# A change to a kernel

A Trainium2 kernel in raw Bass. Each change is traced through the code before it is run; then its result is given, and at the end why.

## The inputs

From the reference program:

~~~python
kernel_name = 'mk_seq_postln_d1_jaxref_r8_3449e5'
~~~

The reference program's inputs, by name, type and shape:

~~~text
L0_attn_x: float32 [2, 1024, 256]
L0_attn_Wq: float32 [256, 256]
L0_attn_Wk: float32 [256, 64]
L0_attn_Wv: float32 [256, 64]
L0_attn_Wo: float32 [256, 256]
L0_ffn_router_w: float32 [8, 256]
L0_ffn_gate_up_proj: float32 [8, 256, 1024]
L0_ffn_down_proj: float32 [8, 512, 256]
L0_ffn_shared_gate_w: float32 [256, 512]
L0_ffn_shared_up_w: float32 [256, 512]
L0_ffn_shared_down_w: float32 [512, 256]
~~~

## The kernel

This version passes the check below. Parts that the changes do not touch are left out, as marked.

~~~python
import concourse.bass as bass
from concourse import mybir
from contextlib import ExitStack
F32 = mybir.dt.float32
BF16 = mybir.dt.bfloat16
I32 = mybir.dt.int32
ALU = mybir.AluOpType
ACT = mybir.ActivationFunctionType
AX = mybir.AxisListType
P = 128
B, T, C = 2, 1024, 256
NTOK = B * T
NH, NG, D = 16, 4, 16
HG = NH // NG
NU = B * NG
E, H, I = 8, 256, 512
KC = C // P
NT = NTOK // P
CH = 512
NCH = NTOK // CH
TPC = CH // P
FC = I // P
NQ = T // P
M_ROWS, AL_ROWS = 3, 4
ROW0 = M_ROWS + AL_ROWS
Q_PART = (0, 0, 0, 1, 1, 2)
K_PART = (0, 1, 2, 0, 1, 0)
K_RUNS = ((0, 3), (3, 2), (5, 1))
TH0 = ROW0 + D * len(Q_PART)
SUBS = 32
TH = NQ * (P // SUBS - 1)
KROWS = TH0 + TH
assert KROWS <= P
SCALE = float(D) ** -0.5
EPS = 1e-5
MT = NTOK // P + E - 1
NZ = 4
VW = D + 1
VP = 32
STEP = 3
LOOPS = (NU - 2) // STEP
assert LOOPS * STEP == NU - 2
CF_ID, CF_SEL, CF_IOTA, CF_LE, CF_THR = 0, 128, 256, 264, 328
CF_J = CF_THR + NT
CF_TOK = CF_J + MT
CF_N = CF_TOK + NT
CB_ID, CB_MQK, CB_TRI, CB_ONE = 0, 128, 256, 384
CB_N = 512
def row_max_tiles():
    tiles = []
    for qi in range(NQ):
        w = min(qi + 1, 4) * P
        heads = [[0, 1, 2, 3]] if qi == 0 else [[0, 1], [2], [3]] if qi == 1 else [[h] for h in range(HG)]
        tiles += [(qi, hs[0], len(hs), 0, w, False) for hs in heads]
        if qi >= 4:
            w = (qi - 3) * P
            per = max(1, 4 * P // w) if w != 3 * P else 1
            tiles += [(qi, h, per, 4 * P, w, True) for h in range(0, HG, per)]
    return tiles
def prob_group(s):
    tiles = []
    for j in range(4):
        if s <= j:
            tiles.append((j, 0, j, s, s == 0, s == j))
        else:
            qi, i, at = NQ - 1 - j, s - j - 1, NQ - 2 - 2 * j
            kb = i if i < at else qi if i == at else i - 1
            tiles.append((j, 1, qi, kb, i == 0, s == GROUPS - 1))
    return sorted(tiles, key=lambda tile: tile[2] != tile[3])
def first_tiles(n):
    lots, i = len(JOBS) - FIRST_A, n - FIRST_A
    return range(i * (NA - 1) // lots, (i + 1) * (NA - 1) // lots)
JOBS = [(c, k) for c in (0, 1) for k in (0, 2)] + [(0, 1), (1, 1)] + [(c, k) for c in (2, 3) for k in (0, 2)] + [
    (2, 1), (3, 1)]
NJ = len(JOBS)
UNIT0_JOBS = 4
FIRST_A = 8
A_TILES = row_max_tiles()
NA = len(A_TILES) + 1
GROUPS = 9
SB = 3
LEAD, AHEAD = 2, 14
LONG, SHORT = "SMSMSMWMSM", "SMSMSMWMS"
ORDER = (SHORT, LONG) * 4 + (SHORT,)
assert NA % 2 == 0 and GROUPS % STEP == 0 and sum(o.count("M") for o in ORDER) == NA
def max_index(u, t, last=False):
    if t == NA - 1:
        return u * NA + NA - 1 if last else (u + 1) * NA + LEAD - 1
    if isinstance(u, int) and u == 0:
        return t
    return u * NA + (t - 1 if t < LEAD else t)
def max_stream(u):
    own = [(u, t) for t in range(NA - 1)]
    if u == 0:
        return own
    return own[:LEAD] + [(u - 1, NA - 1)] + own[LEAD:] + ([(u, NA - 1)] if u == NU - 1 else [])
def layer(nc, x_d, xT_d, wq_d, wk_d, wv_d, wo_d, rt_d, gu_d, dn_d, sg_d, su_d, sd_d, cf_d, cb_d, al_d, one_d, zero_d, thq_d, thk_d,
          out_d):
    with ExitStack() as ctx:
        def sb(name, shape, dt=F32):
            return ctx.enter_context(nc.sbuf_tensor(name, shape, dt))
        def sem(name):
            return ctx.enter_context(nc.semaphore(name))
        qparts_d = nc.dram_tensor("qparts", [3, NU * HG * D, T], BF16, kind="Internal").ap()
        kparts_d = nc.dram_tensor("kparts", [3, NU * D, T], BF16, kind="Internal").ap()
        yT_d = nc.dram_tensor("yT", [2, 4, VP, B * NH, P], F32, kind="Internal").ap()
        rden_d = nc.dram_tensor("rden", [B, 2, 4, NH, P], F32, kind="Internal").ap()
        xs_d = nc.dram_tensor("xs", [MT * P, C + 1], F32, kind="Internal").ap()
        acc_d = nc.dram_tensor("acc", [NTOK + NZ, C], F32, kind="Internal").ap()
        ps = ctx.enter_context(nc.psum_tensor("ps", [P, 8, 512], F32))
# ... lines 111 to 113 left out
        Q6 = [qk16[:, i * HG * T:(i + 1) * HG * T].rearrange("p (h t) -> p h t", h=HG) for i in range(STEP)]
        k_at = STEP * HG * T
        K6 = [qk16[:, k_at + i * T:k_at + (i + 1) * T] for i in range(STEP)]
# ... lines 117 to 121 left out
        probs = sb("probs", [P, 3 * 4, 512])
# ... lines 123 to 134 left out
        cb = sb("cb", [P, CB_N], BF16)
# ... lines 136 to 150 left out
        xsT = [tmp[:, 3584 + i * 256:3584 + (i + 1) * 256].rearrange("p (k t) -> p k t", k=KC) for i in range(2)]
        z = [rows[:, i, 0:C] for i in range(NZ)]
        mx0 = sb("mx0", [P, HG, NQ])
        mx1 = sb("mx1", [P, HG, 4])
        mrest = sb("mrest", [P, HG * NQ])
        mparts = sb("mparts", [P, 3, HG * NQ], BF16)
        mrow = sb("mrow", [3 * HG * NQ, P], BF16)
# ... lines 158 to 162 left out
        lg = sb("lg", [P, NT, E])
        top = sb("top", [P, NT])
        eq = sb("eq", [P, NT, E])
        first = sb("first", [P, NT])
        oh = sb("oh", [P, NT, E])
        oh16 = sb("oh16", [P, NT, E], BF16)
        score = sb("score", [P, NT])
# ... lines 170 to 177 left out
        after = sb("after", [P, MT, E])
# ... lines 179 to 186 left out
        def hidden_part(c, f):
            return hT0 if f == 0 and c % 2 else hT[:, f, :]
        id16 = cb[:, CB_ID:CB_ID + P]
        mask_qk = cb[:, CB_MQK:CB_MQK + P]
        tri = cb[:, CB_TRI:CB_TRI + P]
        ones = cb[:, CB_ONE:CB_ONE + P]
        s_wq, s_w0, s_x, s_wo, s_wsh, s_wgu, s_wdn = (
# ... lines 194 to 200 left out
        s_vinit, s_vs = sem("s_vinit"), sem("s_vs")
        s_aps, s_amax, s_split, s_mparts, s_mrow = (
            sem(n) for n in ("s_aps", "s_amax", "s_split", "s_mparts", "s_mrow"))
        s_st, s_exp, s_mask, s_pv, s_yev = (sem(n) for n in ("s_st", "s_exp", "s_mask", "s_pv", "s_yev"))
        s_yst = [sem(f"s_yst{i}") for i in range(2)]
        s_den, s_rd, s_rds = sem("s_den"), sem("s_rd"), sem("s_rds")
        s_ch = [sem(f"s_ch{i}") for i in range(NCH)]
# ... lines 208 to 222 left out
        S_QK = 16 * (2 + len(Q_PART) + len(K_RUNS))
        def a_bank(u, t):
            if u == 0 and t < NA - 1:
                return t % 3
            return (0, 1, 7)[max_index(u, t, u == NU - 1) % 3]
        block = ctx.enter_context(nc.Block())
        @block.sync
        def _(sp):
            def wait_for(sem, value):
                sp.wait_ge(sem, value)
                sp.sem_inc(s_seen, 1)
            def load_unit(u, i):
                load_unit_head(u, i)
                load_unit_q(u, i)
                load_unit_k(u, i)
            def load_unit_head(u, i):
                sp.dma_start(Q6[i][0:M_ROWS, :, :].rearrange("p h t -> p (h t)"), zero_d).then_inc(s_qk[i], 16)
                sp.dma_start(K6[i][M_ROWS:ROW0, :], al_d[bass.ds(u * AL_ROWS, AL_ROWS), :]).then_inc(s_qk[i], 16)
            def load_unit_q(u, i):
                for s, part in enumerate(Q_PART):
                    r = ROW0 + s * D
                    sp.dma_start(Q6[i][r:r + D, :, :], qparts_d[part, bass.ds(u * HG * D, HG * D), :]
                                 .rearrange("(h d) t -> d h t", h=HG)).then_inc(s_qk[i], 16)
            def load_unit_k(u, i):
                for s, n in K_RUNS:
                    r = ROW0 + s * D
                    sp.dma_start(K6[i][r:r + n * D, :], kparts_d[0:n, bass.ds(u * D, D), :]).then_inc(s_qk[i], 16)
            def store_y(u, bank):
                wait_for(s_yev, u * 2 + (bank + 1 + 2))
                sp.dma_start(yT_d[bank].rearrange("j d h t -> (j d) h t")[:, bass.ds(u * HG, HG), :],
                             yU[:, bank, :].rearrange("p (h t) -> p h t", h=HG)).then_inc(s_yst[bank], 16)
            def max_rows(u, i, last=False):
                sp.wait_ge(s_amax, max_index(u, NA - 1, last) + 1)
                n = HG * NQ
                for p in range(3):
                    sp.dma_start(Q6[i][p:p + 1, :, :].rearrange("o h t -> o (h t)")
                                 .rearrange("o (a b) -> o a b", a=n),
                                 mrow[p * n:(p + 1) * n, :]).then_inc(s_mrow, 16)
            def load_den(b):
                sp.dma_start(den[:, b * P:(b + 1) * P],
                             yT_d[:, :, D, b * NH:(b + 1) * NH, :].rearrange("a j h t -> (a j) h t")
                             ).then_inc(s_den, 16)
            def store_rden(b):
                sp.wait_ge(s_rd, b + 1)
                sp.dma_start(rden_d[b].rearrange("a j h t -> (a j h) t"),
                             den[:, b * P:(b + 1) * P]).then_inc(s_rds, 16)
                sp.wait_ge(s_rds, 16 * (b + 1))
            def load_yT(c):
                b, n = c // 2, D // KC
                for kc in range(KC):
                    for j in range(TPC):
                        sp.dma_start(yTc[c % 3][:, kc, j * P:(j + 1) * P],
                                     yT_d[c % 2, j, kc * n:(kc + 1) * n, b * NH:(b + 1) * NH, :]
                                     ).then_inc(s_ch[c], 16)
            def load_rden(c):
                sp.dma_start(rdc[c % 2].rearrange("h (j t) -> h j t", j=TPC),
                             rden_d[c // 2, c % 2].rearrange("j h t -> h j t")).then_inc(s_ch[c], 16)
            def step(u, k, last=False, more=True):
                if more:
                    sp.wait_ge(s_pv, u * GROUPS + 3)
                    load_unit(u + 2, (k + 2) % STEP)
                store_y(u, 0)
                if not last:
                    max_rows(u + 1, (k + 1) % STEP, isinstance(u, int) and u == NU - 2)
                store_y(u, 1)
            def load_x(c):
                sp.dma_start(xTc[:, c], xT_d[:, c * CH:(c + 1) * CH].rearrange("(k p) t -> p k t", p=P)
                             ).then_inc(s_xT[c], 16)
# ... lines 291 to 354 left out
            def load_tile(j, k):
                sp.dma_start(xs[k], xs_d[bass.ds(j * P, P), :]).then_inc(s_xs[k], 16)
# ... lines 357 to 373 left out
        def _(pe):
# ... lines 375 to 386 left out
            def values(c):
                pe.wait_ge(s_vT, c + 1)
                if c >= 1:
                    pe.wait_ge(s_vev, c)
                for t in range(TPC):
                    mm = pe.transpose(ps[:, 3, t * NG * D:(t + 1) * NG * D], vT[:, t * P:(t + 1) * P],
                                      cf[NG * D:P, CF_ID + NG * D:CF_ID + P])
                mm.then_inc(s_vps, 1)
            def max_tile(u, k, t):
                bank = a_bank(u, t)
                i = max_index(u, t, u == NU - 1)
                if i >= 3:
                    pe.wait_ge(s_amax, i - 2)
                if t == NA - 1:
                    pe.wait_ge(s_mparts, u + 1)
                    pe.transpose(ps[0:3 * HG * NQ, bank, 0:P // 2].bitcast(BF16),
                                 mparts[:, :, :].rearrange("p a b -> p (a b)"), id16).then_inc(s_aps, 1)
                    return
                qi, h0, nh, k0, w, _ = A_TILES[t]
                diag = qi * P - k0
                for i in range(nh):
                    q = Q6[k][0:KROWS, h0 + i, qi * P:(qi + 1) * P]
                    o = ps[:, bank, i * w:(i + 1) * w]
                    masked = diag < w
                    mm = pe.matmul(o, q, K6[k][0:KROWS, k0:k0 + w], start=True, stop=not masked)
                    if masked:
                        mm = pe.matmul(o[:, diag:diag + P], id16, mask_qk, start=False, stop=True)
                mm.then_inc(s_aps, 1)
            def score(u, s, p):
                k, i = u % STEP, u * (4 * GROUPS) + 4 * s + p
                _, _, qi, kb, _, _ = prob_group(s)[p]
                if s == 0 and p == 0:
                    pe.wait_ge(s_mrow, u * 48 + 48)
                    pe.wait_ge(s_vs, u + 1)
                pe.wait_ge(s_exp, i + 1)
                o = ps[:, 4 + i % SB, :]
                pe.matmul(o, K6[k][0:KROWS, kb * P:(kb + 1) * P], Q6[k][0:KROWS, :, qi * P:(qi + 1) * P],
                          start=True, stop=True).then_inc(s_st, 1)
            def weigh(u, s):
                pe.wait_ge(s_exp, u * (4 * GROUPS) + 4 * s + 4 + SB)
                if s <= 1:
                    pe.wait_ge(s_yev, u * 2 + s + 1)
                if s < GROUPS - 1:
                    pe.wait_ge(s_mask, u * (GROUPS - 1) + s + 1)
                for p, (j, bank, _, kb, begins, ends) in enumerate(prob_group(s)):
                    mm = pe.matmul(ps[32 * j:32 * j + VP, 2 + bank, :], Vs[:, u % STEP, kb, :],
                                   probs[:, 4 * (s % 3) + p, :], start=begins, stop=ends, skip_group_check=True)
                mm.then_inc(s_pv, 1)
            def some(todo, n):
                for v, t in todo[:n]:
                    if t == 0:
                        pe.wait_ge(s_qk[v % STEP], S_QK * (v // STEP + 1))
                    max_tile(v, v % STEP, t)
                del todo[:n]
            def step(u):
                todo = max_stream(u + 1)[AHEAD:] if u + 1 < NU else []
                if u + 2 < NU:
                    todo += max_stream(u + 2)[:AHEAD]
                for s in range(1, GROUPS + 1):
                    at = 0
                    for c in ORDER[s - 1]:
                        if c == "M":
                            some(todo, 1)
                        elif c == "W":
                            weigh(u, s - 1)
                        elif s < GROUPS or u + 1 < NU:
                            score(u + s // GROUPS, s % GROUPS, at)
                            at += 1
                assert not todo
# ... lines 456 to 474 left out
            def spread(c):
                pe.wait_ge(s_ch[c], 16 * (KC * TPC + 1))
                if c >= 2:
                    pe.wait_ge(s_yn, c - 1)
                pe.matmul(ps[:, c % 2, :], sel, rdc[c % 2], start=True, stop=True).then_inc(s_rb, 1)
# ... lines 480 to 506 left out
            def gate_up(n):
                c, f = n // FC, n % FC
                if n >= 2:
                    pe.wait_ge(s_h, n - 1)
                for w, bank, done in ((wsg, 0, s_g), (wsu, 1, s_u)):
                    for kc in range(KC):
                        mm = pe.matmul(ps[:, bank + 2 * (n % 2), :], w[:, kc, f * P:(f + 1) * P],
                                       x1T[:, kc, c * CH:(c + 1) * CH], start=kc == 0, stop=kc == KC - 1)
                    mm.then_inc(done, 1)
# ... lines 516 to 525 left out
            def rows_T(j):
                k = j % 2
                pe.wait_ge(s_xs[k], (j // 2 + 1) * 16)
                if j >= 1:
                    pe.wait_ge(s_ete, j)
                for kc in range(KC):
                    mm = pe.transpose(ps[:, 6, kc * P:(kc + 1) * P], xs[k][:, kc * P:(kc + 1) * P], idf)
                mm.then_inc(s_et, 1)
# ... lines 534 to 586 left out
            def hidden_T(j):
                k = j % 2
                pe.wait_ge(s_eh, j + 1)
                if j >= 2:
                    pe.wait_ge(s_ehe, j - 1)
                for f in range(FC):
                    mm = pe.transpose(ps[:, 4 + k, f * P:(f + 1) * P], eh[k][:, f * P:(f + 1) * P], idf)
                mm.then_inc(s_eht, 1)
            def expert_down(j):
                pe.wait_ge(s_ehe, j + 1)
                if j >= 1:
                    pe.wait_ge(s_z, j)
                for f in range(FC):
                    mm = pe.matmul(ps[:, 7, 0:H], ehT[j % 2][:, f, :],
                                   wdn[:, bass.ds(experts[j] * (FC * H) + f * H, H)],
                                   start=f == 0, stop=f == FC - 1)
                mm.then_inc(s_ed, 1)
# ... lines 604 to 615 left out
        def _(act):
            def put_values(c):
                act.wait_ge(s_vps, c + 1)
                b = c // 2
                for t in range(TPC):
                    kb = (c % 2) * TPC + t
                    ins = act.activation(V_all[:, b * NG:(b + 1) * NG, kb, 0:D],
                                         ps[:, 3, t * NG * D:(t + 1) * NG * D].rearrange("p (g d) -> p g d", g=NG),
                                         ACT.Copy)
                ins.then_inc(s_vev, 1)
            later_loads = [(x_all[:], x_d, s_x), (wo[:], wo_d, s_wo), (rt[:], rt_d, s_wo), (wsg[:], sg_d, s_wsh),
                           (wsu[:], su_d, s_wsh), (wsd[:], sd_d, s_wsh)]
            for n in range(NJ):
                c, k = JOBS[n]
                m = P if k < 2 else NG * D
                act.wait_ge(s_prj, n + 1)
                if n >= 3:
                    act.wait_ge(s_pw[n % 3], 16 * (n // 3))
                act.activation(parts0[n % 3][0:m, 0, :], ps[0:m, 4 + n % 4, :], ACT.Copy).then_inc(s_ph, 1)
                i = 2 * (n - FIRST_A - 1)
                for dst, src, done in later_loads[i:i + 2] if i >= 0 else []:
                    act.dma_start(dst, src.rearrange("(k p) n -> p k n", p=P)).then_inc(done, 16)
                if k == 2:
                    if c >= 1:
                        act.wait_ge(s_vps, c)
                    act.activation(vT, ps[NG * D:P, 4 + n % 4, :], ACT.Copy).then_inc(s_vT, 1)
                if n and JOBS[n - 1][1] == 2:
                    put_values(JOBS[n - 1][0])
            def weights(u, s):
                for p in range(4):
                    act.wait_ge(s_st, u * (4 * GROUPS) + 4 * s + p + 1)
                    if p == 0:
                        act.wait_ge(s_pv, u * GROUPS + s + 1)
                    act.activation(probs[:, 4 * (s % 3) + p, :], ps[:, 4 + (4 * s + p) % SB, :], ACT.Exp, scale=SCALE
                                   ).then_inc(s_exp, 1)
            def step(u, last=False):
                for s in range(1, GROUPS):
                    weights(u, s)
                    if s == 4:
                        act.wait_ge(s_pv, u * GROUPS + 4 + 3)
                        act.wait_ge(s_yst[0], u * 16 + 16)
                        act.activation(yU[:, 0, :], ps[:, 2, :], ACT.Copy).then_inc(s_yev, 1)
                if not last:
                    weights(u + 1, 0)
                act.wait_ge(s_pv, u * GROUPS + GROUPS + 3)
                act.wait_ge(s_yst[1], u * 16 + 16)
                act.activation(yU[:, 1, :], ps[:, 3, :], ACT.Copy).then_inc(s_yev, 1)
            weights(0, 0)
            with act.Fori(0, LOOPS, 1) as it:
                for k in range(STEP):
                    step(it * STEP + k)
            for u in range(LOOPS * STEP, NU):
                step(u, last=u == NU - 1)
            for c in range(NCH):
                for kc in range(KC):
                    act.wait_ge(s_tp, KC * c + kc + 1)
                    act.activation(x1T[:, kc, c * CH:(c + 1) * CH], ps[:, 4 + kc, :], ACT.Copy).then_inc(s_x1T, 1)
            act.wait_ge(s_rt, 2)
            act.activation(score[:], top[:], ACT.Exp, scale=-1.0).then_inc(s_ez, 1)
            for n in range(NCH * FC):
                act.wait_ge(s_g, n + 1)
# ... lines 677 to 679 left out
            def rows_T(j):
                k = j % 2
                act.wait_ge(s_et, j + 1)
                if j >= 2:
                    act.wait_ge(s_eu, j - 1)
                act.activation(xsT[k].rearrange("p k t -> p (k t)"), ps[:, 6, 0:C], ACT.Copy).then_inc(s_ete, 1)
                act.activation(tok[:, j:j + 1], xs[k][:, C:C + 1], ACT.Copy).then_inc(s_tok, 1)
            def silu(j):
                k = j % 2
                act.wait_ge(s_eg, j + 1)
                if j >= 2:
                    act.wait_ge(s_eh, j - 1)
                act.activation(esG[k], ps[:, 2 * k, :], ACT.Silu).then_inc(s_es, 1)
            def hidden_T(j):
                k = j % 2
                act.wait_ge(s_eht, j + 1)
                if j >= 2:
                    act.wait_ge(s_ed, j - 1)
                act.activation(ehT[k].rearrange("p f t -> p (f t)"), ps[:, 4 + k, :], ACT.Copy).then_inc(s_ehe, 1)
# ... lines 699 to 707 left out
        @block.vector
        def _(dve):
            def reduce_tile(u, t):
                qi, h0, nh, k0, w, second = A_TILES[t]
                dve.wait_ge(s_aps, max_index(u, t) + 1)
                o = mx1[:, h0:h0 + nh, qi - 4] if second else mx0[:, h0:h0 + nh, qi]
                dve.tensor_reduce(o, ps[:, a_bank(u, t), 0:nh * w].rearrange("p (h w) -> p h w", h=nh), AX.X,
                                  ALU.max).then_inc(s_amax, 1)
            for n in range(NJ):
                m = P if JOBS[n][1] < 2 else NG * D
# ... lines 718 to 722 left out
                dve.wait_ge(s_pr, n + 1)
                dve.tensor_copy(md, rest).then_inc(s_pm, 1)
                if n >= FIRST_A:
                    for t in first_tiles(n):
                        reduce_tile(0, t)
            dve.wait_ge(s_vev, NCH)
            dve.memset(credit[:, 0:1], 0.0).then_inc(s_exp, SB)
            dve.memset(credit[:, 1:2], 0.0).then_inc(s_pv, 3)
            dve.memset(credit[:, 2:3], 0.0).then_inc(s_yev, 2)
            dve.memset(credit[:, 3:4], 0.0).then_inc(s_yst[0], 16)
            dve.memset(credit[:, 4:5], 0.0).then_inc(s_yst[1], 16)
            def split_max(u):
                dve.wait_ge(s_amax, max_index(u, NA - 2) + 1)
                dve.tensor_tensor(mx0[:, :, 4:NQ], mx0[:, :, 4:NQ], mx1[:], ALU.max).then_inc(s_split, 1)
                dve.wait_ge(s_split, u * 4 + 1)
                m = mx0[:, :, :].rearrange("p h q -> p (h q)")
                dve.tensor_scalar(mparts[:, 0, :], m, -1.0, None, ALU.mult).then_inc(s_split, 1)
                dve.wait_ge(s_split, u * 4 + 2)
                dve.scalar_tensor_tensor(mrest[:], m, -1.0, mparts[:, 0, :], ALU.mult, ALU.subtract
                                         ).then_inc(s_split, 1)
                dve.wait_ge(s_split, u * 4 + 3)
                dve.tensor_copy(mparts[:, 1, :], mrest[:]).then_inc(s_split, 1)
                dve.wait_ge(s_split, u * 4 + 4)
                dve.tensor_tensor(mparts[:, 2, :], mrest[:], mparts[:, 1, :], ALU.subtract).then_inc(s_mparts, 1)
            def turned_max(u):
                dve.wait_ge(s_aps, max_index(u, NA - 1, u == NU - 1) + 1)
                if u > 0:
                    dve.wait_ge(s_mrow, u * 48)
                dve.tensor_copy(mrow[:], ps[0:3 * HG * NQ, a_bank(u, NA - 1), 0:P // 2].bitcast(BF16)
                                ).then_inc(s_amax, 1)
            split_max(0)
            for u in range(1, NU):
                for v, t in max_stream(u):
                    if t == NA - 1:
                        turned_max(v)
                    else:
                        reduce_tile(v, t)
                        if t == NA - 2:
                            split_max(v)
            def invert(b):
                dve.wait_ge(s_den, 16 * (b + 1))
                dve.reciprocal(den[:, b * P:(b + 1) * P], den[:, b * P:(b + 1) * P]).then_inc(s_rd, 1)
            invert(0)
            def normalise(c):
                dve.wait_ge(s_rb, c + 1)
                dve.tensor_tensor(yTc[c % 3], yTc[c % 3], ps[:, c % 2:c % 2 + 1, :].broadcast_to([P, KC, CH]), ALU.mult
                                  ).then_inc(s_yn, 1)
            def residual(c):
                for n in range(c * TPC, (c + 1) * TPC):
                    dve.wait_ge(s_op, n + 1)
                    dve.tensor_tensor(x_all[:, n, :], ps[:, 2 + n % 2, 0:C], x_all[:, n, :], ALU.add).then_inc(s_res, 1)
                    dve.wait_ge(s_res, n + 1)
                    dve.bn_stats(bst[:, n, :], x_all[:, n, :]).then_inc(s_bn, 1)
                for i, n in enumerate(range(c * TPC, (c + 1) * TPC)):
                    dve.wait_ge(s_bn, 2 * TPC * c + i + 1)
                    dve.bn_aggr(mv[:, n, :], bst[:, n, :]).then_inc(s_bn, 1)
            def scale_rows(c):
                for n in range(c * TPC, (c + 1) * TPC):
                    ins = dve.tensor_scalar(x_all[:, n, :], x_all[:, n, :], mv[:, n, 0:1], rstd[:, n:n + 1],
                                            ALU.subtract, ALU.mult)
                return ins
# ... lines 784 to 796 left out
            def chain(ins):
                count[0] += 1
                ins.then_inc(s_rt, 1)
                dve.wait_ge(s_rt, count[0])
            def over_e(ap):
                return ap.rearrange("p (n o) -> p n o", o=1).broadcast_to([P, NT, E])
# ... lines 803 to 814 left out
            def hidden(n):
                c, f = n // FC, n % FC
                dve.wait_ge(s_sg, n + 1)
                dve.wait_ge(s_u, n + 1)
                if f == 0 and c >= 2:
                    dve.wait_ge(s_dn, TPC * (c - 1))
                elif f >= 1 and c >= 1:
                    dve.wait_ge(s_dn, TPC * c)
                dve.tensor_tensor(hidden_part(c, f), sG[n % 2], ps[:, 2 * (n % 2) + 1, :], ALU.mult).then_inc(s_h, 1)
# ... lines 824 to 859 left out
            def hidden_rows(j):
                k = j % 2
                dve.wait_ge(s_es, j + 1)
                dve.wait_ge(s_eu, j + 1)
                if j >= 2:
                    dve.wait_ge(s_eht, j - 1)
                dve.tensor_tensor(eh[k], esG[k], ps[:, 2 * k + 1, :], ALU.mult).then_inc(s_eh, 1)
            def add_rows(j):
                k = j % NZ
                dve.wait_ge(s_ed, j + 1)
                dve.wait_ge(s_zin[k], (j // NZ + 1) * 16)
                dve.tensor_tensor(z[k], ps[:, 7, 0:H], z[k], ALU.add).then_inc(s_z, 1)
                dve.wait_ge(s_z, j + 1)
                dve.bn_stats(zst[k][:], z[k]).then_inc(s_zst, 1)
                dve.wait_ge(s_zst, j + 1)
                dve.bn_aggr(zmv[k][:], zst[k][:]).then_inc(s_zmv, 1)
            def finish(j):
                k = j % NZ
                dve.wait_ge(s_zmv, j + 1)
                dve.wait_ge(s_zrs, 2 * j + 2)
                dve.tensor_scalar(z[k], z[k], zmv[k][:, 0:1], zrs[k][:], ALU.subtract, ALU.mult).then_inc(s_fin, 1)
# ... lines 881 to 889 left out
        def _(pool):
            pool.memset(V_all[:, :, :, D:VW], 1.0).then_inc(s_vinit, 1)
            pool.memset(Vs[:], 0.0).then_inc(s_vinit, 1)
            pool.memset(rows[:, :, 0:C], 0.0).then_inc(s_zero, 1)
            for i in range(NZ):
                pool.memset(rows[:, i::NZ, C:C + 1], float(NTOK + i)).then_inc(s_zero, 1)
            pool.memset(half[:], -0.5).then_inc(s_half, 1)
            for n in range(NJ):
                m = P if JOBS[n][1] < 2 else NG * D
                pool.wait_ge(s_pm, n + 1)
                pool.tensor_tensor(parts0[n % 3][0:m, 2, :], rest0[n % 3][0:m, :], parts0[n % 3][0:m, 1, :],
                                   ALU.subtract).then_inc(s_pl, 1)
            pool.wait_ge(s_vinit, 2)
            pool.wait_ge(s_vev, NCH)
            def values(u, k):
                pool.tensor_copy(Vs[:, k, :, 0:VW], V_all[:, bass.ds(u, 1), :, :].rearrange("p o n d -> p (o n) d")
                                 ).then_inc(s_vs, 1)
            for u in range(2):
                values(u, u)
            def load_gate_up(e):
                pool.dma_start(wgu[:, e * KC * 2 * I:(e + 1) * KC * 2 * I].rearrange("p (k n) -> p k n", k=KC),
                               gu_d[e].rearrange("(k p) n -> p k n", p=P)).then_inc(s_wgu, 16)
            def zero_slots():
                pool.wait_ge(s_zero, 1 + NZ)
                xs_t = xs_d.rearrange("(n p) c -> p n c", p=P)
                pool.dma_start(xs_t[:, 0:NT, :], rows[:]).then_inc(s_zf, 16)
                pool.dma_start(xs_t[:, NT:MT, :], rows[:, 0:MT - NT, :]).then_inc(s_zf, 16)
                pool.dma_start(acc_d[NTOK:NTOK + NZ, :], rows[0:NZ, 0, 0:C]).then_inc(s_zf, 16)
            zero = pool.to_reg(0.0)
            def mask_probs(u, s):
                pool.wait_ge(s_exp, u * (4 * GROUPS) + 4 * s + 1 + SB)
                tile = probs[:, 4 * (s % 3), :].rearrange("p (h t) -> p h t", h=HG)
                pool.affine_select(tile, tile, [[0, HG], [1, P]], ALU.is_ge, zero, base=0, channel_multiplier=-1
                                   ).then_inc(s_mask, 1)
            for u in range(NU):
                for s in range(GROUPS - 1):
                    mask_probs(u, s)
                    if s == 1 and u + 2 < NU:
                        pool.wait_ge(s_pv, u * GROUPS + 3)
                        values(u + 2, (u + 2) % STEP)
                    if s == 3 and u == 1:
                        zero_slots()
                    if s in (3, 5) and 2 <= u < NU - 2:
                        load_gate_up(2 * u - 4 + s // 5)
            def inverse_root(c, done, value, out_sem, n_out):
                v = slice(c * TPC, (c + 1) * TPC)
                pool.wait_ge(done, value)
                pool.tensor_scalar(rstd[:, v], mv[:, v, 1], EPS, None, ALU.add).then_inc(s_half, 1)
                pool.wait_ge(s_half, n_out)
                pool.tensor_tensor(rstd[:, v], rstd[:, v], half[:, v], ALU.pow).then_inc(out_sem, 1)
# ... lines 940 to 954 left out
            def fetch(j):
                pool.wait_ge(s_tok, j + 1)
                if j >= NZ:
                    pool.wait_ge(s_out[j % NZ], (j // NZ) * 16)
                pool.indirect_dma_start(z[j % NZ], None, acc_d, bass.IndirectOffsetOnAxis(ap=tok[:, j:j + 1], axis=0)
                                        ).then_inc(s_zin[j % NZ], 16)
            def spread_of(j):
                k = j % NZ
                pool.wait_ge(s_zmv, j + 1)
                pool.tensor_scalar(zrs[k][:], zmv[k][:, 1:2], EPS, None, ALU.add).then_inc(s_zrs, 1)
                pool.wait_ge(s_zrs, 2 * j + 1)
                pool.tensor_tensor(zrs[k][:], zrs[k][:], half[:, 0:1], ALU.pow).then_inc(s_zrs, 1)
            def store(j):
                pool.wait_ge(s_fin, j + 1)
                pool.indirect_dma_start(out_d, bass.IndirectOffsetOnAxis(ap=tok[:, j:j + 1], axis=0), z[j % NZ], None
                                        ).then_inc(s_out[j % NZ], 16)
# ... lines 971 to 979 left out
def constants():
# ... lines 981 to 987 left out
    cf[:, CF_LE:CF_LE + E * E] = (np.arange(E)[None, :] <= np.arange(E)[:, None]).ravel()
    cf[:, CF_J:CF_J + MT] = np.arange(MT)
    cf[:, CF_TOK:CF_TOK + NT] = np.arange(NT)[None, :] * P + np.arange(P)[:, None]
    big = -3e38
    a = np.arange(P)
    cb = np.zeros((P, CB_N), np.float32)
    cb[:, CB_ID:CB_ID + P] = np.eye(P)
    cb[:, CB_MQK:CB_MQK + P] = np.where(a[None, :] > a[:, None], big, 0)
    cb[:, CB_TRI:CB_TRI + P] = a[:, None] < a[None, :]
    cb[:, CB_ONE:CB_ONE + P] = 1
    cb = cb.astype(bf16)
    base = 2.0 ** (-2.0 ** -1)
# ... lines 1000 to 1007 left out
    zero = np.zeros((M_ROWS, HG * T), bf16)
    at = np.array([t for t in range(T) if t % P and t % SUBS == 0])
    thk = (np.arange(T)[None, :] >= at[:, None]).astype(bf16)
    thq = np.tile(np.where(np.arange(T)[None, :] < at[:, None], -1e37, 0), (1, HG)).astype(bf16)
    return {"cf": cf, "cb": cb, "al": al, "one": one, "zero": zero, "thq": thq, "thk": thk}
def kernel(L0_attn_x, L0_attn_Wq, L0_attn_Wk, L0_attn_Wv, L0_attn_Wo, L0_ffn_router_w, L0_ffn_gate_up_proj,
# ... lines 1014 to 1027 left out
    aps = [nc.dram_tensor(f"in_{n}", a.shape, mybir.dt.from_np(a.dtype), kind="ExternalInput").ap()
           for n, a in arrays.items()]
    out = nc.dram_tensor("out", (NTOK + NZ, C), F32, kind="ExternalOutput").ap()
# ... lines 1031 to 1034 left out
~~~

## The check

Each version is built for the chip and then run in the instruction-level simulator with its race detector on. The run must end, and the outputs must be finite and agree with the reference within bounds. A version can fail by a data race, a semaphore race, a deadlock, NaN or inf, wrong values, a read of memory that it has not written, or a refusal by the build. The simulator fills memory that was never written with NaN and refuses most reads of bytes that still belong to an earlier tile. The race detector takes semaphore waits and drains, with what follows from them, as order. Queue order serves between TensorE's matmuls and transposes, except in the row-tile case below; on another engine it does not order a compute instruction's write after an earlier compute instruction's read, whatever the distance. It also counts as data races, when nothing orders them, two engines on one PSUM bank and 32-partition quadrant, reads included; two matmuls from different row tiles of one tiling mode into one bank and quadrant; and two Pool instructions in which different Q7 cores both read or both write the same 16 partitions, the cores being counted from each operand's start partition. A wait on an engine's compute instruction covers its earlier compute instructions. Most reads of SBUF or PSUM bytes last written under another tensor's name are refused, padding included.

## Change 1, to the kernel above

~~~diff
--- before.py
+++ after.py
@@ -44,19 +44,23 @@
 CF_J = CF_THR + NT
 CF_TOK = CF_J + MT
 CF_N = CF_TOK + NT
-CB_ID, CB_MQK, CB_TRI, CB_ONE = 0, 128, 256, 384
-CB_N = 512
+CB_ID, CB_TRI, CB_ONE = 0, 128, 256
+CB_N = 384
 def row_max_tiles():
-    tiles = []
+    beside = []
+    for qi in range(1, NQ):
+        w = min(qi, 4) * P
+        per = 4 * P // w if w != 3 * P else 1
+        beside += [(qi, h, per, 0, w, LEFT) for h in range(0, HG, per)]
+        if qi > 4:
+            w = (qi - 4) * P
+            per = 4 * P // w if w != 3 * P else 1
+            beside += [(qi, h, per, 4 * P, w, RIGHT) for h in range(0, HG, per)]
+    tiles, n = [], len(beside) - 1
     for qi in range(NQ):
-        w = min(qi + 1, 4) * P
-        heads = [[0, 1, 2, 3]] if qi == 0 else [[0, 1], [2], [3]] if qi == 1 else [[h] for h in range(HG)]
-        tiles += [(qi, hs[0], len(hs), 0, w, False) for hs in heads]
-        if qi >= 4:
-            w = (qi - 3) * P
-            per = max(1, 4 * P // w) if w != 3 * P else 1
-            tiles += [(qi, h, per, 4 * P, w, True) for h in range(0, HG, per)]
-    return tiles
+        tiles.append((qi, 0, HG, qi * P, P, DIAG))
+        tiles += beside[n * qi // NQ:n * (qi + 1) // NQ]
+    return tiles + beside[n:]
 def prob_group(s):
     tiles = []
     for j in range(4):
@@ -70,19 +74,23 @@
 def first_tiles(n):
     lots, i = len(JOBS) - FIRST_A, n - FIRST_A
     return range(i * (NA - 1) // lots, (i + 1) * (NA - 1) // lots)
+LEFT, RIGHT, DIAG = range(3)
 JOBS = [(c, k) for c in (0, 1) for k in (0, 2)] + [(0, 1), (1, 1)] + [(c, k) for c in (2, 3) for k in (0, 2)] + [
     (2, 1), (3, 1)]
 NJ = len(JOBS)
 UNIT0_JOBS = 4
 FIRST_A = 8
+LEAD, AHEAD = 2, 14
+BEHIND, ND = 4, 2
 A_TILES = row_max_tiles()
 NA = len(A_TILES) + 1
+BESIDE = NA - 1 - NQ
+LEAD_BESIDE = sum(tile[5] != DIAG for tile in A_TILES[:LEAD])
 GROUPS = 9
 SB = 3
-LEAD, AHEAD = 2, 14
 LONG, SHORT = "SMSMSMWMSM", "SMSMSMWMS"
-ORDER = (SHORT, LONG) * 4 + (SHORT,)
-assert NA % 2 == 0 and GROUPS % STEP == 0 and sum(o.count("M") for o in ORDER) == NA
+ORDER = (SHORT, LONG) * 4 + ("SMSMSMWS",)
+assert GROUPS % STEP == 0 and sum(o.count("M") for o in ORDER) == NA
 def max_index(u, t, last=False):
     if t == NA - 1:
         return u * NA + NA - 1 if last else (u + 1) * NA + LEAD - 1
@@ -94,6 +102,24 @@
     if u == 0:
         return own
     return own[:LEAD] + [(u - 1, NA - 1)] + own[LEAD:] + ([(u, NA - 1)] if u == NU - 1 else [])
+def is_diag(t):
+    return t < NA - 1 and A_TILES[t][5] == DIAG
+def reduce_order(u):
+    own, late = max_stream(u), []
+    out = []
+    for at, (v, t) in enumerate(own):
+        if is_diag(t):
+            late.append((at + BEHIND, (v, t)))
+        else:
+            out.append((v, t))
+        while late and late[0][0] <= at:
+            out.append(late.pop(0)[1])
+    assert not late
+    return out
+FREED_BY_ACT = [is_diag(t) for u in range(NU) for _, t in max_stream(u)]
+def freed(i):
+    n = sum(FREED_BY_ACT[:i + 1])
+    return i + 1 - n, n
 def layer(nc, x_d, xT_d, wq_d, wk_d, wv_d, wo_d, rt_d, gu_d, dn_d, sg_d, su_d, sd_d, cf_d, cb_d, al_d, one_d, zero_d, thq_d, thk_d,
           out_d):
     with ExitStack() as ctx:
@@ -151,7 +177,8 @@
         xsT = [tmp[:, 3584 + i * 256:3584 + (i + 1) * 256].rearrange("p (k t) -> p k t", k=KC) for i in range(2)]
         z = [rows[:, i, 0:C] for i in range(NZ)]
         mx0 = sb("mx0", [P, HG, NQ])
-        mx1 = sb("mx1", [P, HG, 4])
+        mx1 = sb("mx1", [P, HG, 3])
+        dg = [sb(f"dg{i}", [P, HG * P])[:, :] for i in range(ND)]
         mrest = sb("mrest", [P, HG * NQ])
         mparts = sb("mparts", [P, 3, HG * NQ], BF16)
         mrow = sb("mrow", [3 * HG * NQ, P], BF16)
@@ -163,6 +190,7 @@
         lg = sb("lg", [P, NT, E])
         top = sb("top", [P, NT])
         eq = sb("eq", [P, NT, E])
+        mxd, mxs = eq[:, 0:HG, :], eq[:, HG:2 * HG, :]
         first = sb("first", [P, NT])
         oh = sb("oh", [P, NT, E])
         oh16 = sb("oh16", [P, NT, E], BF16)
@@ -187,7 +215,6 @@
         def hidden_part(c, f):
             return hT0 if f == 0 and c % 2 else hT[:, f, :]
         id16 = cb[:, CB_ID:CB_ID + P]
-        mask_qk = cb[:, CB_MQK:CB_MQK + P]
         tri = cb[:, CB_TRI:CB_TRI + P]
         ones = cb[:, CB_ONE:CB_ONE + P]
         s_wq, s_w0, s_x, s_wo, s_wsh, s_wgu, s_wdn = (
@@ -201,6 +228,7 @@
         s_vinit, s_vs = sem("s_vinit"), sem("s_vs")
         s_aps, s_amax, s_split, s_mparts, s_mrow = (
             sem(n) for n in ("s_aps", "s_amax", "s_split", "s_mparts", "s_mrow"))
+        s_dcopy, s_dcut, s_dmax = (sem(n) for n in ("s_dcopy", "s_dcut", "s_dmax"))
         s_st, s_exp, s_mask, s_pv, s_yev = (sem(n) for n in ("s_st", "s_exp", "s_mask", "s_pv", "s_yev"))
         s_yst = [sem(f"s_yst{i}") for i in range(2)]
         s_den, s_rd, s_rds = sem("s_den"), sem("s_rd"), sem("s_rds")
@@ -225,6 +253,8 @@
             if u == 0 and t < NA - 1:
                 return t % 3
             return (0, 1, 7)[max_index(u, t, u == NU - 1) % 3]
+        def turn_count(u, last=False):
+            return NU * BESIDE + NU if last else (u + 1) * BESIDE + u + 1 + LEAD_BESIDE
         block = ctx.enter_context(nc.Block())
         @block.sync
         def _(sp):
@@ -252,7 +282,7 @@
                 sp.dma_start(yT_d[bank].rearrange("j d h t -> (j d) h t")[:, bass.ds(u * HG, HG), :],
                              yU[:, bank, :].rearrange("p (h t) -> p h t", h=HG)).then_inc(s_yst[bank], 16)
             def max_rows(u, i, last=False):
-                sp.wait_ge(s_amax, max_index(u, NA - 1, last) + 1)
+                sp.wait_ge(s_amax, turn_count(u, last))
                 n = HG * NQ
                 for p in range(3):
                     sp.dma_start(Q6[i][p:p + 1, :, :].rearrange("o h t -> o (h t)")
@@ -396,21 +426,20 @@
                 bank = a_bank(u, t)
                 i = max_index(u, t, u == NU - 1)
                 if i >= 3:
-                    pe.wait_ge(s_amax, i - 2)
+                    beside, diag = freed(i - 3)
+                    if FREED_BY_ACT[i - 3]:
+                        pe.wait_ge(s_dcopy, diag)
+                    else:
+                        pe.wait_ge(s_amax, beside)
                 if t == NA - 1:
                     pe.wait_ge(s_mparts, u + 1)
                     pe.transpose(ps[0:3 * HG * NQ, bank, 0:P // 2].bitcast(BF16),
                                  mparts[:, :, :].rearrange("p a b -> p (a b)"), id16).then_inc(s_aps, 1)
                     return
                 qi, h0, nh, k0, w, _ = A_TILES[t]
-                diag = qi * P - k0
                 for i in range(nh):
-                    q = Q6[k][0:KROWS, h0 + i, qi * P:(qi + 1) * P]
-                    o = ps[:, bank, i * w:(i + 1) * w]
-                    masked = diag < w
-                    mm = pe.matmul(o, q, K6[k][0:KROWS, k0:k0 + w], start=True, stop=not masked)
-                    if masked:
-                        mm = pe.matmul(o[:, diag:diag + P], id16, mask_qk, start=False, stop=True)
+                    mm = pe.matmul(ps[:, bank, i * w:(i + 1) * w], Q6[k][0:KROWS, h0 + i, qi * P:(qi + 1) * P],
+                                   K6[k][0:KROWS, k0:k0 + w], start=True, stop=True)
                 mm.then_inc(s_aps, 1)
             def score(u, s, p):
                 k, i = u % STEP, u * (4 * GROUPS) + 4 * s + p
@@ -623,6 +652,12 @@
                                          ps[:, 3, t * NG * D:(t + 1) * NG * D].rearrange("p (g d) -> p g d", g=NG),
                                          ACT.Copy)
                 ins.then_inc(s_vev, 1)
+            def copy_diag(u, t, bank):
+                n = NQ * u + A_TILES[t][0]
+                act.wait_ge(s_aps, max_index(u, t) + 1)
+                if A_TILES[t][0] >= ND or not (isinstance(u, int) and u == 0):
+                    act.wait_ge(s_dmax, n - (ND - 1))
+                act.activation(dg[A_TILES[t][0] % ND], ps[:, bank, :], ACT.Copy).then_inc(s_dcopy, 1)
             later_loads = [(x_all[:], x_d, s_x), (wo[:], wo_d, s_wo), (rt[:], rt_d, s_wo), (wsg[:], sg_d, s_wsh),
                            (wsu[:], su_d, s_wsh), (wsd[:], sd_d, s_wsh)]
             for n in range(NJ):
@@ -641,31 +676,50 @@
                     act.activation(vT, ps[NG * D:P, 4 + n % 4, :], ACT.Copy).then_inc(s_vT, 1)
                 if n and JOBS[n - 1][1] == 2:
                     put_values(JOBS[n - 1][0])
-            def weights(u, s):
-                for p in range(4):
-                    act.wait_ge(s_st, u * (4 * GROUPS) + 4 * s + p + 1)
-                    if p == 0:
-                        act.wait_ge(s_pv, u * GROUPS + s + 1)
-                    act.activation(probs[:, 4 * (s % 3) + p, :], ps[:, 4 + (4 * s + p) % SB, :], ACT.Exp, scale=SCALE
-                                   ).then_inc(s_exp, 1)
-            def step(u, last=False):
-                for s in range(1, GROUPS):
-                    weights(u, s)
+                if n > FIRST_A:
+                    for t in first_tiles(n - 1):
+                        if is_diag(t):
+                            copy_diag(0, t, a_bank(0, t))
+            for t in first_tiles(NJ - 1):
+                if is_diag(t):
+                    copy_diag(0, t, a_bank(0, t))
+            for v, t in max_stream(1)[:AHEAD]:
+                if is_diag(t):
+                    copy_diag(v, t, a_bank(v, t))
+            def weight(u, s, p):
+                act.wait_ge(s_st, u * (4 * GROUPS) + 4 * s + p + 1)
+                if p == 0:
+                    act.wait_ge(s_pv, u * GROUPS + s + 1)
+                act.activation(probs[:, 4 * (s % 3) + p, :], ps[:, 4 + (4 * s + p) % SB, :], ACT.Exp, scale=SCALE
+                               ).then_inc(s_exp, 1)
+            def step(u, like):
+                todo = max_stream(like + 1)[AHEAD:] if like + 1 < NU else []
+                if like + 2 < NU:
+                    todo += max_stream(like + 2)[:AHEAD]
+                for s in range(1, GROUPS + 1):
+                    at = 0
+                    for c in ORDER[s - 1]:
+                        if c == "M" and todo:
+                            v, t = todo.pop(0)
+                            if is_diag(t):
+                                copy_diag(u + v - like, t, a_bank(v, t))
+                        elif c == "S" and (s < GROUPS or like + 1 < NU):
+                            weight(u + s // GROUPS, s % GROUPS, at)
+                            at += 1
                     if s == 4:
                         act.wait_ge(s_pv, u * GROUPS + 4 + 3)
                         act.wait_ge(s_yst[0], u * 16 + 16)
                         act.activation(yU[:, 0, :], ps[:, 2, :], ACT.Copy).then_inc(s_yev, 1)
-                if not last:
-                    weights(u + 1, 0)
                 act.wait_ge(s_pv, u * GROUPS + GROUPS + 3)
                 act.wait_ge(s_yst[1], u * 16 + 16)
                 act.activation(yU[:, 1, :], ps[:, 3, :], ACT.Copy).then_inc(s_yev, 1)
-            weights(0, 0)
+            for p in range(4):
+                weight(0, 0, p)
             with act.Fori(0, LOOPS, 1) as it:
                 for k in range(STEP):
-                    step(it * STEP + k)
+                    step(it * STEP + k, k)
             for u in range(LOOPS * STEP, NU):
-                step(u, last=u == NU - 1)
+                step(u, u)
             for c in range(NCH):
                 for kc in range(KC):
                     act.wait_ge(s_tp, KC * c + kc + 1)
@@ -708,9 +762,14 @@
         @block.vector
         def _(dve):
             def reduce_tile(u, t):
-                qi, h0, nh, k0, w, second = A_TILES[t]
+                qi, h0, nh, k0, w, kind = A_TILES[t]
+                if kind == DIAG:
+                    dve.wait_ge(s_dcut, NQ * u + qi + 1)
+                    dve.tensor_reduce(mxd[:, :, qi], dg[qi % ND].rearrange("p (h w) -> p h w", h=HG), AX.X, ALU.max
+                                      ).then_inc(s_dmax, 1)
+                    return
                 dve.wait_ge(s_aps, max_index(u, t) + 1)
-                o = mx1[:, h0:h0 + nh, qi - 4] if second else mx0[:, h0:h0 + nh, qi]
+                o = mx1[:, h0:h0 + nh, qi - 5] if kind == RIGHT else mx0[:, h0:h0 + nh, qi]
                 dve.tensor_reduce(o, ps[:, a_bank(u, t), 0:nh * w].rearrange("p (h w) -> p h w", h=nh), AX.X,
                                   ALU.max).then_inc(s_amax, 1)
             for n in range(NJ):
@@ -723,8 +782,8 @@
                 dve.wait_ge(s_pr, n + 1)
                 dve.tensor_copy(md, rest).then_inc(s_pm, 1)
                 if n >= FIRST_A:
-                    for t in first_tiles(n):
-                        reduce_tile(0, t)
+                    for i in first_tiles(n):
+                        reduce_tile(*reduce_order(0)[i])
             dve.wait_ge(s_vev, NCH)
             dve.memset(credit[:, 0:1], 0.0).then_inc(s_exp, SB)
             dve.memset(credit[:, 1:2], 0.0).then_inc(s_pv, 3)
@@ -732,17 +791,20 @@
             dve.memset(credit[:, 3:4], 0.0).then_inc(s_yst[0], 16)
             dve.memset(credit[:, 4:5], 0.0).then_inc(s_yst[1], 16)
             def split_max(u):
-                dve.wait_ge(s_amax, max_index(u, NA - 2) + 1)
-                dve.tensor_tensor(mx0[:, :, 4:NQ], mx0[:, :, 4:NQ], mx1[:], ALU.max).then_inc(s_split, 1)
-                dve.wait_ge(s_split, u * 4 + 1)
-                m = mx0[:, :, :].rearrange("p h q -> p (h q)")
+                dve.wait_ge(s_amax, freed(max_index(u, NA - 2))[0])
+                dve.tensor_tensor(mx0[:, :, 5:NQ], mx0[:, :, 5:NQ], mx1[:], ALU.max).then_inc(s_split, 1)
+                dve.wait_ge(s_split, u * 5 + 1)
+                dve.wait_ge(s_dmax, (u + 1) * NQ)
+                dve.tensor_tensor(mxs, mx0[:], mxd, ALU.max).then_inc(s_split, 1)
+                dve.wait_ge(s_split, u * 5 + 2)
+                m = mxs.rearrange("p h q -> p (h q)")
                 dve.tensor_scalar(mparts[:, 0, :], m, -1.0, None, ALU.mult).then_inc(s_split, 1)
-                dve.wait_ge(s_split, u * 4 + 2)
+                dve.wait_ge(s_split, u * 5 + 3)
                 dve.scalar_tensor_tensor(mrest[:], m, -1.0, mparts[:, 0, :], ALU.mult, ALU.subtract
                                          ).then_inc(s_split, 1)
-                dve.wait_ge(s_split, u * 4 + 3)
+                dve.wait_ge(s_split, u * 5 + 4)
                 dve.tensor_copy(mparts[:, 1, :], mrest[:]).then_inc(s_split, 1)
-                dve.wait_ge(s_split, u * 4 + 4)
+                dve.wait_ge(s_split, u * 5 + 5)
                 dve.tensor_tensor(mparts[:, 2, :], mrest[:], mparts[:, 1, :], ALU.subtract).then_inc(s_mparts, 1)
             def turned_max(u):
                 dve.wait_ge(s_aps, max_index(u, NA - 1, u == NU - 1) + 1)
@@ -750,15 +812,16 @@
                     dve.wait_ge(s_mrow, u * 48)
                 dve.tensor_copy(mrow[:], ps[0:3 * HG * NQ, a_bank(u, NA - 1), 0:P // 2].bitcast(BF16)
                                 ).then_inc(s_amax, 1)
+            dve.wait_ge(s_vinit, 3)
             split_max(0)
             for u in range(1, NU):
-                for v, t in max_stream(u):
+                for i, (v, t) in enumerate(reduce_order(u)):
                     if t == NA - 1:
                         turned_max(v)
                     else:
                         reduce_tile(v, t)
-                        if t == NA - 2:
-                            split_max(v)
+                    if i == NA - 1:
+                        split_max(u)
             def invert(b):
                 dve.wait_ge(s_den, 16 * (b + 1))
                 dve.reciprocal(den[:, b * P:(b + 1) * P], den[:, b * P:(b + 1) * P]).then_inc(s_rd, 1)
@@ -890,16 +953,28 @@
         def _(pool):
             pool.memset(V_all[:, :, :, D:VW], 1.0).then_inc(s_vinit, 1)
             pool.memset(Vs[:], 0.0).then_inc(s_vinit, 1)
+            pool.memset(mx0[:, :, 0:1], -3e38).then_inc(s_vinit, 1)
             pool.memset(rows[:, :, 0:C], 0.0).then_inc(s_zero, 1)
             for i in range(NZ):
                 pool.memset(rows[:, i::NZ, C:C + 1], float(NTOK + i)).then_inc(s_zero, 1)
             pool.memset(half[:], -0.5).then_inc(s_half, 1)
+            zero, least = pool.to_reg(0.0), pool.to_reg(-3e38)
+            def cut_diag(u, t):
+                n = NQ * u + A_TILES[t][0]
+                pool.wait_ge(s_dcopy, n + 1)
+                tile = dg[n % ND].rearrange("p (h w) -> p h w", h=HG)
+                pool.affine_select(tile, tile, [[0, HG], [-1, P]], ALU.is_ge, least, base=0, channel_multiplier=1
+                                   ).then_inc(s_dcut, 1)
             for n in range(NJ):
                 m = P if JOBS[n][1] < 2 else NG * D
                 pool.wait_ge(s_pm, n + 1)
                 pool.tensor_tensor(parts0[n % 3][0:m, 2, :], rest0[n % 3][0:m, :], parts0[n % 3][0:m, 1, :],
                                    ALU.subtract).then_inc(s_pl, 1)
-            pool.wait_ge(s_vinit, 2)
+                if n >= FIRST_A:
+                    for t in first_tiles(n):
+                        if is_diag(t):
+                            cut_diag(0, t)
+            pool.wait_ge(s_vinit, 3)
             pool.wait_ge(s_vev, NCH)
             def values(u, k):
                 pool.tensor_copy(Vs[:, k, :, 0:VW], V_all[:, bass.ds(u, 1), :, :].rearrange("p o n d -> p (o n) d")
@@ -915,22 +990,37 @@
                 pool.dma_start(xs_t[:, 0:NT, :], rows[:]).then_inc(s_zf, 16)
                 pool.dma_start(xs_t[:, NT:MT, :], rows[:, 0:MT - NT, :]).then_inc(s_zf, 16)
                 pool.dma_start(acc_d[NTOK:NTOK + NZ, :], rows[0:NZ, 0, 0:C]).then_inc(s_zf, 16)
-            zero = pool.to_reg(0.0)
             def mask_probs(u, s):
                 pool.wait_ge(s_exp, u * (4 * GROUPS) + 4 * s + 1 + SB)
                 tile = probs[:, 4 * (s % 3), :].rearrange("p (h t) -> p h t", h=HG)
                 pool.affine_select(tile, tile, [[0, HG], [1, P]], ALU.is_ge, zero, base=0, channel_multiplier=-1
                                    ).then_inc(s_mask, 1)
+            for v, t in max_stream(1)[:AHEAD]:
+                if is_diag(t):
+                    cut_diag(v, t)
+            mask_probs(0, 0)
             for u in range(NU):
-                for s in range(GROUPS - 1):
-                    mask_probs(u, s)
-                    if s == 1 and u + 2 < NU:
+                todo = max_stream(u + 1)[AHEAD:] if u + 1 < NU else []
+                if u + 2 < NU:
+                    todo += max_stream(u + 2)[:AHEAD]
+                for s in range(1, GROUPS + 1):
+                    at = 0
+                    for c in ORDER[s - 1]:
+                        if c == "M" and todo:
+                            v, t = todo.pop(0)
+                            if is_diag(t):
+                                cut_diag(v, t)
+                        elif c == "S" and (s < GROUPS or u + 1 < NU):
+                            if at == 0 and s != GROUPS - 1:
+                                mask_probs(u + s // GROUPS, s % GROUPS)
+                            at += 1
+                    if s == 2 and u + 2 < NU:
                         pool.wait_ge(s_pv, u * GROUPS + 3)
                         values(u + 2, (u + 2) % STEP)
-                    if s == 3 and u == 1:
+                    if s == 4 and u == 1:
                         zero_slots()
-                    if s in (3, 5) and 2 <= u < NU - 2:
-                        load_gate_up(2 * u - 4 + s // 5)
+                    if s in (4, 6) and 2 <= u < NU - 2:
+                        load_gate_up(2 * u - 4 + s // 6)
             def inverse_root(c, done, value, out_sem, n_out):
                 v = slice(c * TPC, (c + 1) * TPC)
                 pool.wait_ge(done, value)
@@ -988,11 +1078,9 @@
     cf[:, CF_LE:CF_LE + E * E] = (np.arange(E)[None, :] <= np.arange(E)[:, None]).ravel()
     cf[:, CF_J:CF_J + MT] = np.arange(MT)
     cf[:, CF_TOK:CF_TOK + NT] = np.arange(NT)[None, :] * P + np.arange(P)[:, None]
-    big = -3e38
     a = np.arange(P)
     cb = np.zeros((P, CB_N), np.float32)
     cb[:, CB_ID:CB_ID + P] = np.eye(P)
-    cb[:, CB_MQK:CB_MQK + P] = np.where(a[None, :] > a[:, None], big, 0)
     cb[:, CB_TRI:CB_TRI + P] = a[:, None] < a[None, :]
     cb[:, CB_ONE:CB_ONE + P] = 1
     cb = cb.astype(bf16)
~~~

### Trace

1. Diff in order.
 - Constants: CB_MQK is dropped and CB_N becomes 384. Row-max tiles split into LEFT/RIGHT (strictly earlier keys) and eight DIAG tiles.
 - LEAD, AHEAD and ORDER move or change; BEHIND=4, ND=2; new `reduce_order`, `freed`.
 - SBUF: mx1 narrows to 3 columns, dg0/dg1 are added (2 KiB per partition each), and mxd/mxs are views of `eq`. New semaphores: s_dcopy, s_dcut, s_dmax.
 - SP: `max_rows` waits for `turn_count`. PE: waits split between s_dcopy and s_amax; the mask matmul goes.
 - ACT: copies diagonal banks to dg, order interleaved as on PE. DVE: reduces dg late; split_max has five s_split steps.
 - Pool: memset of mx0 column 0, `cut_diag`, masks and loads re-ordered.

2. Tile counts. Beside tiles for qi=1..7: 1, 2, 4, 4, 5, 6, 8 = 30. With 8 diagonals that is 38, so NA=39. ORDER has (4+5)*4+3 = 39 M's, as asserted, and every string has four S's. Cuts 29*q//8 = 0,3,7,10,14,18,21,25,29 put diagonals at t=0,4,9,13,18,23,27,32. The last tile, t=37, is beside, so LEAD_BESIDE=1.

3. Coverage. LEFT has w=qi*128 up to qi=4, then 512; RIGHT has (qi-4)*128 for qi=5..7, stored at `qi - 5`, three columns as mx1 now has. DIAG covers keys of the own block for four heads: 4*128=512 columns, one bank, each with its own start. The select keeps p-w>=0, matching the old mask that hit w>p. Threshold rows add multiples of -1e37 only for future keys; they stay finite and are overwritten by -3e38. Values agree.

4. Who writes mx0 column 0? No reduce does, as beside starts at qi=1. `pool.memset(mx0[:, :, 0:1], -3e38)` does, third on s_vinit, and DVE has `dve.wait_ge(s_vinit, 3)` before `split_max(0)`. mxd is fully written by eight reduces; split_max waits `s_dmax, (u + 1) * NQ`. E=8=NQ, so the eq views are [P,4,8] and congruent.

5. Index arithmetic. Unit 0 has indices 0..37. Stream 1 starts at 38; its t=1 is 39, the turn 40, t=2 is 41, t=37 is 76; stream 2 starts at 77. Unit 7 ends with t=37 at 310 and the turn at 311. FREED_BY_ACT has 38+6*39+40=312 entries. Since 39 is divisible by 3, the bank of a diagonal tile does not depend on the unit from unit 1 on, so ACT's `a_bank(v, t)` inside Fori is right for both trips, though v is only 1..4 there.

6. Do the s_amax counts match DVE's order? Non-diagonals leave `reduce_order` in stream order, so the k-th increment is the k-th beside or turn. Turn of u: 30(u+1) besides, u+1 turns, one lead beside: `turn_count`. For u=0 that is 32; last is 248. Both fit.

7. Can a bank be overwritten while ACT reads it? Index 3 waits freed(0)=(0,1), hence s_dcopy>=1; index 7 waits s_dcopy>=2 for t=4. A beside index waits its own s_amax count. One consumer per tile, so each bank is handed on in full.

8. Bank 7 is now first met at index 38, where projection job 11 also used it. The wait is freed(35): 36-8=28 on s_amax. Only 28 entries of `reduce_order(0)` precede lot 11, diagonals included, so the 28th beside falls in lot 11, after DVE's own job 11 work, which follows ACT's s_ph copy. Closed. Bank 2 was read by ACT at t=23 and 32; the s_yev credit comes after DVE has reduced both, following s_dcut and s_dcopy.

9. dg slots. Copy n waits `s_dmax, n - (ND - 1)`: the reduce of n-2 is done, and it waited for the cut. NQ is even, so n%2 equals qi%2. Unit 0 omits the wait only for qi 0 and 1. Copy, cut and reduce each follow a semaphore. The WAR across engines is thus ordered.

10. Does the prologue lock? DVE at n=8 reduces 1,2,3,d0,5,6,7,8,d4. Both diagonals need ACT's copies at n=9, behind s_prj>=10. Pool at n=8 also stands in the cut, but job 8's s_pl is already given. DVE at n=9 ends with t=19 and at n=10 with t=28, each one lot further on; PE needs only freed(16) and freed(25) there, both already reduced. Whether PE issues job 9 before t=3 lies in left-out project/job lines, so that point stays open. ACT's use of `first_tiles(n - 1)` at n is consistent with such an order but does not prove it.

11. Steady state: ACT, Pool and PE walk the same M/S string. Positions in a stream are 0,5,10,14,19,24,28,33, next 39. Copy n needs diagonal n-2 reduced, which comes after position(n-2)+4; two diagonals are at least 9 apart, so only earlier tiles are needed. The tightest is d2 of unit u+2: M number 36, needing d0, behind turn u+1 (M 28) and split_max(u+1). That needs d7 of u+1, M number 20, earlier in ACT and Pool alike. turned_max(u+1) needs s_mrow for u, issued in SP's preceding step. No cycle appears.

12. Ends. At u=6, 26 tiles meet 39 M's; the `and todo` test skips the rest. At u=7 no tiles and no next scores. Stream 7 has 40 entries: i=38 is t=37, so split_max(7) precedes turned_max(7). Masks: (0,0) first, then s=1..7 and the next unit's 0, eight per unit as PE expects. `values(u + 2)` now comes after mask (u,2), but PE needs it only at score(u+2,0).

13. split_max: five increments, waits 5u+1..5u+5, each before its dependent read. Reads of mx0, mxd and mxs are complete by later waits on s_split, so next-unit reduces and the router's use of eq are ordered. mparts is rewritten only after turned_max saw the transpose finish.

14. Reuse of banks 0 and 1 by `spread`: it waits s_ch, which follows the rden load, s_rds, s_rd and invert(0), issued after every reduce and turn. Last readers are covered.

15. Operands. Pool works on dg in SBUF, never PSUM; ACT reads PSUM legally, as the Trainium skill's PSUM page lists. dg adds 4 KiB less 256 B and 16 B; the total cannot be formed from printed lines. `NQ * u` and a sum of two register expressions are new forms; the builder's handling is unknown.

16. Weighing: no fault follows from the printed lines. Riskiest is ACT's PSUM read of a diagonal bank with the delayed dg reduce, closed by `pe.wait_ge(s_dcopy, diag)` and `act.wait_ge(s_dmax, n - (ND - 1))`. The remaining doubts are a prologue deadlock in unseen PE order and space. The forecast is a pass.

Verdict before the run: it passes the check (chance of passing: 79 in 100).

### Result

The version passed the check. It also gave the right result on a Trainium2 chip.

## Why change 1 passed

A near version deadlocked:

~~~text
DeadlockException: Deadlock detected!
simulate(): machine quiescent with 24 timeline(s) still parked — deadlock:
  core 0 I-111: parked on SemWait { wait: SyncWait { sync_type: semaphore, id: 115, ant_name: Some("s_pl"), wait_mode: sem_ge_imm, wait_value: Some(10), wait_reg: None }, receive_overhead_ns: 0 }
  core 0 I-4719: parked on SemWait { wait: SyncWait { sync_type: semaphore, id: 111, ant_name: Some("s_prj"), wait_mode: sem_ge_imm, wait_value: Some(11), wait_reg: None }, receive_overhead_ns: 4 }
[cut]
~~~

From that version to this one:

~~~diff
--- before.py
+++ after.py
@@ -971,11 +971,8 @@
                 pool.tensor_tensor(parts0[n % 3][0:m, 2, :], rest0[n % 3][0:m, :], parts0[n % 3][0:m, 1, :],
                                    ALU.subtract).then_inc(s_pl, 1)
-                if n > FIRST_A:
-                    for t in first_tiles(n - 1):
+                if n >= FIRST_A:
+                    for t in first_tiles(n):
                         if is_diag(t):
                             cut_diag(0, t)
-            for t in first_tiles(NJ - 1):
-                if is_diag(t):
-                    cut_diag(0, t)
             pool.wait_ge(s_vinit, 3)
             pool.wait_ge(s_vev, NCH)
~~~

The prologue is the place most easily broken, since a diagonal crosses ACT, Pool and DVE between projection jobs. `first_tiles(8)` is 0 to 8, with diagonals t=0 and t=4. The first nine entries of `reduce_order(0)` are 1, 2, 3, d0, 5, 6, 7, 8, d4, so DVE needs `s_dcut` 1 and 2 before it reaches job 9 and its s_pm increment.

This version cuts them in Pool's own n=8 pass: `for t in first_tiles(n)` under `if n >= FIRST_A`, before `pool.wait_ge(s_pm, n + 1)` for job 9. ACT copies them in its n=9 pass, behind `s_prj` 10. Job 8's s_pl increment has then already been issued.

The near version cut `first_tiles(n - 1)` at n=9, behind s_pm >= 10. DVE could not give that increment before the cut, and Pool could not cut before the increment. Pool's s_pl stops at 9, which fits the parked wait for 10. The parked wait on `s_prj` for 11 is likely ACT at n=10; if so, ACT had issued both copies. The message names neither engine.

The rule comes from the code: a cut must precede any Pool wait that DVE meets only after that cut. `copy_diag`'s waits on `s_dmax` and PE's on `s_dcopy` order the reuse of dg slots and banks.

The trace in hindsight. The forecast was right. Step 10 decided it: it found that DVE's first lot needs both diagonals and that Pool enters the cut with job 8's s_pl already given. It did not follow the s_pm 10 wait behind the cut, so the exact cycle avoided was never stated. No step's result is false, but step 2 gives a wrong reason: LEAD_BESIDE is 1 because, of the first LEAD = 2 tiles, t=0 is a diagonal and t=1 is beside, not because t=37 is beside. Step 10's open point, PE's order of job 9 against the tiles, rested on left-out lines. Step 8 relied on DVE's job lines, partly left out, and step 15 left space and register expressions open. The passing run settles that the kernel builds, fits and ends; the chip gave the right result too.

To carry over. When a reduction inside a software-pipelined prologue gains a stage on another engine, list for each lot which job's wait stands before that stage, and check that the consumer reaches that job's increment without needing the stage's result.
